# A change to a kernel

A Trainium2 kernel in raw Bass. Each change is traced through the code before it is run; then its result is given, and at the end why.

## The kernel

This version passes the check below. Parts that the changes do not touch are left out, as marked.

~~~python
from contextlib import ExitStack
import numpy as np
import concourse.bass as bass
from concourse import mybir
F32 = mybir.dt.float32
F16 = mybir.dt.float16
I32 = mybir.dt.int32
I8 = mybir.dt.int8
ALU = mybir.AluOpType
ACT = mybir.ActivationFunctionType
AX = mybir.AxisListType
ALL_MAX = bass.bass_isa.ReduceOp.max
P = 128
QUAD = 32
BANK = 512
# ... lines 16 to 19 left out
BLOCK = 64
# ... lines 21 to 25 left out
LEVELS = len(NF4) - 1
# ... lines 27 to 45 left out
        self.sem, self.base, self.off = sem, 0, 0
# ... lines 47 to 53 left out
def layer(nc, x, wq, bq, wk, bk, wv, bv, w1, w2, w3, out):
    TOK, E = x.shape[-2:]
    FF = w1.shape[0]
    HD = QUAD
    HEADS = E // HD
    C = E // P
    T = TOK // P
    SB = TOK // BANK
    ST_BLOCK = BANK // P
    FT = FF // P
    REST = FF - FT * P
    NB = E // BLOCK
    HALVES = E // BANK
    GROUP = 2
# ... lines 68 to 71 left out
    with ExitStack() as whole:
        def sem(name):
            return whole.enter_context(nc.semaphore(name))
        def keep(name, shape, dt=F32):
            return whole.enter_context(nc.sbuf_tensor(name, shape, dt))
        bank = whole.enter_context(nc.psum_tensor("bank", [P, 8, BANK], F32))
        ident = keep("ident", [P, P])
# ... lines 79 to 103 left out
        with nc.Block() as block:
            @block.sync
            def _(sp):
                both(attend_sync, feed_sync, sp)
            @block.gpsimd
            def _(pool):
                both(attend_gpsimd, feed_gpsimd, pool)
            @block.vector
            def _(dve):
                both(attend_vector, feed_vector, dve)
            @block.scalar
            def _(act):
                both(attend_scalar, feed_scalar, act)
            @block.tensor
            def _(pe):
                both(attend_tensor, feed_tensor, pe)
def attention(nc, g):
    C, T, E, NB, FT, REST, HEADS, HD, ST_BLOCK = (g[k] for k in "C T E NB FT REST HEADS HD ST_BLOCK".split())
    bank, ident, sem = g["bank"], g["ident"], g["sem"]
# ... lines 123 to 131 left out
    with ExitStack() as mine:
        def sb(name, shape, dt=F32):
            return mine.enter_context(nc.sbuf_tensor(name, shape, dt))
        wT_hi = sb("wT_hi", [P, 3, C, E], F16)
# ... lines 136 to 138 left out
        LOADS = 8
# ... lines 140 to 146 left out
        TURN = 6
        w_in = [[sem(f"w_in{m}_{k}") for k in range(LOADS)] for m in range(3)]
# ... lines 149 to 155 left out
        w_turned = sem("w_turned")
        w_hi_done = sem("w_hi_done")
        w_lo_done = sem("w_lo_done")
# ... lines 159 to 167 left out
        held = sem("held")
        def load_x(sp, n, slot):
            sp.dma_start(x_nat[:, slot], x_dram[bass.ds(n * P, P), :]).then_inc(x_in[slot], 16)
        def load_res(sp, n):
            sp.dma_start(x_res[:], x_dram[bass.ds(n * P, P), :]).then_inc(res_in, 16)
        def moments(dve, rows, part, mv, ve, ready):
            for h in range(2):
                last = nc.vector.bn_stats(part[:, h], rows[:, h * BANK:(h + 1) * BANK])
            seq.mark(last)
            seq.wait(dve)
            dve.sem_inc(held, 1)
# ... lines 179 to 181 left out
        def norm_stats(dve, n, slot, loaded):
            dve.wait_ge(x_in[slot], 16 * loaded)
# ... lines 184 to 187 left out
        def norm_apply(dve, n, slot):
            dve.wait_ge(rstd_ready, n + 1)
            nc.vector.tensor_scalar(x_nat[:, slot], x_nat[:, slot], mean_var[:, 0:1], rstd[:, 0:1],
                                    ALU.subtract, ALU.mult).then_inc(normed, 1)
        def turn(rows, done):
            for h in range(2):
                for c in range(4 * h, 4 * h + 4):
                    last = nc.tensor.transpose(bank[:, TURN + h, (c % 4) * P:(c % 4 + 1) * P], rows[:, c * P:(c + 1) * P], ident[:])
                last.then_inc(done, 1)
        def split_hi(act, n, hi, turned, hi_done):
            for h in range(2):
                act.wait_ge(turned, 2 * n + h + 1)
                nc.scalar.activation(hi[:, 4 * h:4 * h + 4].rearrange("p c s -> p (c s)"), bank[:, TURN + h],
                                     ACT.Copy, scale=X_SCALE).then_inc(hi_done, 1)
        def split_lo(dve, n, lo, hi, hi_done, lo_done):
            for h in range(2):
                dve.wait_ge(hi_done, 2 * n + h + 1)
                nc.vector.scalar_tensor_tensor(lo[:, 4 * h:4 * h + 4].rearrange("p c s -> p (c s)"), bank[:, TURN + h], X_SCALE,
                                               hi[:, 4 * h:4 * h + 4].rearrange("p c s -> p (c s)"),
                                               ALU.mult, ALU.subtract).then_inc(lo_done, 1)
        RING = 4
        FILLS = C * 2
        PART = C // LOADS
# ... lines 211 to 213 left out
        with (nc.sbuf_tensor("w_raw1", [P, C, E], F32) as w_raw1, nc.sbuf_tensor("w_raw2", [P, C, E], F32) as w_raw2,
# ... lines 215 to 218 left out
            def _(sp):
                for m in range(3):
                    rows = w_qkv[m].rearrange("(t p) d -> p t d", p=P)
                    for k in range(LOADS):
                        part = slice(k * PART, (k + 1) * PART)
                        sp.dma_start(w_raw[m][:, part], rows[:, part]).then_inc(w_in[m][k], 16)
                sp.wait_ge(w_turned, FILLS)
                load_x(sp, 0, 0)
                load_x(sp, 1, 1)
                for m in range(3):
                    sp.dma_start(bias[:, m], b_qkv[m].rearrange("(o n) -> o n", o=1).to_broadcast([P, E])).then_inc(bias_in, 16)
            @block.gpsimd
            def _(pool):
                pool.memset(ident[:], 0.0).then_inc(consts_set, 1)
# ... lines 233 to 247 left out
            def _(dve):
                def look(m, k):
                    dve.wait_ge(w_in[m][k], 16)
# ... lines 251 to 270 left out
                for m in range(3):
                    dve.wait_ge(scale_set, m + 1)
                    for f in range(FILLS):
                        n = m * FILLS + f
                        c, half = f // 2, f % 2
                        dst = (slice(None), m, c, slice(half * BANK, half * BANK + BANK))
                        dve.wait_ge(w_hi_done, n + 1)
                        nc.vector.scalar_tensor_tensor(wT_lo[dst], bank[:, n % RING], w_scale[:, m:m + 1], wT_hi[dst],
                                                       ALU.mult, ALU.subtract).then_inc(w_lo_done, 1)
# ... lines 280 to 288 left out
                dve.wait_ge(lo_looked, 3 * C)
                nc.vector.tensor_reduce(lo_sum[:, 0:1], lo_sums[:], AX.X, ALU.max).then_inc(lo_sum_ready, 1)
            @block.scalar
            def _(act):
                def look_at_lo(q):
                    act.wait_ge(w_lo_done, 2 * q + 2)
# ... lines 295 to 298 left out
                for m in range(3):
                    act.wait_ge(scale_set, m + 1)
                    for f in range(FILLS):
                        n = m * FILLS + f
                        c, half = f // 2, f % 2
                        act.wait_ge(w_turned, n + 1)
                        nc.scalar.activation(wT_hi[:, m, c, half * BANK:half * BANK + BANK], bank[:, n % RING],
                                             ACT.Copy, scale=w_scale[:, m:m + 1]).then_inc(w_hi_done, 1)
# ... lines 307 to 311 left out
            def _(pe):
                pe.wait_ge(consts_set, 5 + LEVELS)
                for m in range(3):
                    for k in range(LOADS):
                        pe.wait_ge(w_in[m][k], 16)
                    for f in range(FILLS):
                        n = m * FILLS + f
                        c, half = f // 2, f % 2
                        if n >= RING:
                            pe.wait_ge(w_lo_done, n - RING + 1)
                        for j in range(BANK // P):
                            t = half * (BANK // P) + j
                            last = nc.tensor.transpose(bank[:, n % RING, j * P:(j + 1) * P],
                                                       w_raw[m][:, t, c * P:(c + 1) * P], ident[:])
                        last.then_inc(w_turned, 1)
# ... lines 327 to 369 left out
        PROJ_RING = 4
# ... lines 371 to 383 left out
        def middle_steps(eng, step, feed):
# ... lines 385 to 388 left out
            step(T - 1, 1, None, normalize=False, feed=feed)
        def last_steps(step, feed):
            step(T, 0, None, project=False, normalize=False, feed=feed)
            step(T + 1, 1, None, project=False, normalize=False, attend=False, feed=feed)
        IN_LOOP = (5, 4)
        assert FT == 2 + 3 * LOOP + 1 and REST
        def looks(n, u, it):
# ... lines 396 to 398 left out
            tiles = {0: (0,), 1: (1,), T - 2: (FT - 1, FT)}.get(n, ())
            return [(tile, m, tile * 3 + m, P if tile < FT else REST) for tile in tiles for m in range(3)]
        def sync(sp, feed):
            def load_ff(tile, m, j, rows):
                first = tile * P
                sp.wait_ge(absmax_done, j + 1)
                if m == 2:
                    sp.sem_inc(held, 1)
                if m < 2:
                    sp.dma_start(ff_raw[0:rows], (w1, w2)[m][bass.ds(first, rows), :]).then_inc(ff_in, 16)
                else:
                    sp.dma_start(ff_raw[:, 0:C * rows].rearrange("p (t h) -> p t h", t=C),
                                 w3.rearrange("(t p) h -> p t h", p=P)[:, :, bass.ds(first, rows)]).then_inc(ff_in, 16)
            def step(n, u, it, project=True, normalize=True, attend=True, end=True, feed=None):
                todo = looks(n, u, it)
                if normalize and not (it is None and n + 2 >= T):
# ... lines 415 to 421 left out
                if feed and attend and not project:
# ... lines 423 to 426 left out
                    sp.wait_ge(x2_out, 32 * (T - ST_BLOCK + 1))
# ... lines 428 to 440 left out
                if end:
                    sp.wait_ge(x2_lo_done, 2 * n)
                    sp.sem_inc(held, 1)
                    for dram, part in ((x2_hi_dram, x2_hi), (x2_lo_dram, x2_lo)):
                        sp.dma_start(dram[bass.ds((n - 2) * P, P), :], part[:].rearrange("p c s -> p (c s)")).then_inc(x2_out, 16)
# ... lines 446 to 448 left out
            sp.sem_inc(x2_out, 32)
            all_steps(sp, step, feed)
            sp.wait_ge(x1_out, 16 * T)
            sp.wait_ge(x2_out, 32 * (T + 1))
# ... lines 453 to 469 left out
        def vector(dve, feed):
            def evacuate(n, u, m, h):
                i = 2 * m + h
                cols = slice(h * BANK, (h + 1) * BANK)
                dve.wait_ge(projected, 6 * n + i + 1)
                nc.vector.scalar_tensor_tensor(qkv[:, m, cols], bank[:, (6 * u + i) % PROJ_RING], un_scale[:, m:m + 1],
                                               bias[:, m, cols], ALU.mult, ALU.add).then_inc(evacuated, 1)
            def look_at(tile, m, j, rows):
                dve.wait_ge(ff_in, 16 * (j + 1))
                if m < 2:
                    part, blocks = slice(0, rows), NB
                else:
                    part, blocks = slice(0, P), C * rows // BLOCK
                if rows == P:
                    to = absmax[:].rearrange("p t m b -> p (t m b)")[:, bass.ds(j * NB, NB)]
                else:
                    to = absmax[part, tile, m, 0:NB] if m < 2 else absmax[:, tile, m, 0::P // rows]
                nc.vector.tensor_reduce(to, ff_raw[part, 0:blocks * BLOCK].rearrange("p (b e) -> p b e", e=BLOCK),
                                        AX.X, ALU.max, apply_absolute_value=True).then_inc(absmax_done, 1)
            def step(n, u, it, project=True, normalize=True, attend=True, end=True, feed=None):
# ... lines 490 to 525 left out
                if attend:
# ... lines 527 to 529 left out
                    nc.vector.tensor_tensor(probs[:], scores, row_max[:].unsqueeze(2).to_broadcast([P, QUAD, HEADS]),
                                            ALU.subtract).then_inc(centered, 1)
                    if feed:
                        next(feed)
                if end:
                    dve.wait_ge(rstd2_ready, n - 1)
                    dve.wait_ge(x1_out, 16 * (n - 1))
                    nc.vector.tensor_scalar(x_res[:], x_res[:], mean_var2[:, 0:1], rstd2[:, 0:1],
                                            ALU.subtract, ALU.mult).then_inc(normed2, 1)
# ... lines 539 to 576 left out
                if it is not None or n + 2 < T:
# ... lines 578 to 583 left out
            dve.sem_inc(absmax_done, 1)
            dve.sem_inc(x2_lo_done, 2)
            dve.wait_ge(consts_set, 5 + LEVELS)
# ... lines 587 to 590 left out
        def scalar(act, feed):
            def place(diag, compact, done):
                for rows in quadrants:
                    last = nc.scalar.activation(diag[rows, :, rows], compact[rows].rearrange("p (t h) -> p t h", h=HEADS), ACT.Copy)
                last.then_inc(done, 1)
# ... lines 596 to 625 left out
        def tensor(pe, feed):
            def project_one(n, u, it, m, with_lo, between=None):
                for h in range(2):
                    i = 2 * m + h
                    to = bank[:, (6 * u + i) % PROJ_RING]
                    cols = slice(h * BANK, (h + 1) * BANK)
# ... lines 632 to 634 left out
                    for c in range(C):
                        passes.append((xT_hi[:, u, c], wT_hi[:, m, c, cols]))
                        if with_lo:
                            passes.append((xT_hi[:, u, c], wT_lo[:, m, c, cols]))
                        passes.append((xT_lo[:, u, c], wT_hi[:, m, c, cols]))
                    skip = len(passes) * 2 // 3 if with_lo else len(passes) // 2
                    slots = 2 * len(passes) - skip
                    for j, (x, w) in enumerate(passes):
                        ins = nc.tensor.matmul(to, x, w, start=j == 0, stop=j == len(passes) - 1)
                        if j == len(passes) - 1:
                            ins.then_inc(projected, 1)
                        slot = h * len(passes) + j - skip
                        if between and slot >= 0:
                            between(slot * QUAD // slots, (slot + 1) * QUAD // slots)
            def step(n, u, it, project=True, normalize=True, attend=True, end=True, feed=None,
                         with_lo=False):
                def score(first, last):
                    if first == 0:
# ... lines 653 to 656 left out
                    for t in range(first, last):
                        ins = nc.tensor.matmul(scores[:, t], q_diag[:, t], kT[:, t], start=True, stop=True)
                    if last == QUAD:
                        ins.then_inc(scores_done, 1)
                def mix(first, last):
                    if first == 0:
                        pe.wait_ge(p_placed, n)
                        pe.wait_ge(v_ready, n)
                    for t in range(first, last):
                        ins = nc.tensor.matmul(context[:, t], p_diag[:, t], vT[:, t], start=True, stop=True)
                    if last == QUAD:
# ... lines 668 to 671 left out
                elif attend:
                    score(0, QUAD)
                if normalize:
# ... lines 675 to 677 left out
                    turn(x_nat[:, 1 - u], x_turned)
                if project:
                    project_one(n, u, it, 1, with_lo)
                if end:
# ... lines 682 to 686 left out
                    turn(x_res[:], x2_turned)
                if project:
                    project_one(n, u, it, 2, with_lo, mix if attend else None)
                elif attend:
# ... lines 691 to 705 left out
            last_steps(step, feed)
        return sync, gpsimd, vector, scalar, tensor, ff_raw, x1_out, x2_out
def feed_forward(nc, g):
    C, T, E, NB, FT, REST, SB, HALVES, GROUP, ST_BLOCK = (g[k] for k in "C T E NB FT REST SB HALVES GROUP ST_BLOCK".split())
    bank, ident, sem = g["bank"], g["ident"], g["sem"]
    absmax, compare_bias, power = (g[k] for k in "absmax compare_bias power".split())
    top, top_all, pow2, inv_pow2, w_scale, un_scale = (g[k] for k in "top top_all pow2 inv_pow2 w_scale un_scale".split())
# ... lines 713 to 719 stand in the diff
    WINDOWS = 6
    STEP_STARTS = (0, 17, 34, 50, 66, 78, 6 * LEVELS)
    with ExitStack() as mine:
# ... lines 723 to 738 stand in the diff
        acc = sb("acc", [P, T, E])
        spare = g["ff_raw"]
        squares = spare[:, 0:(FT + 1) * 2 * NB].rearrange("p (t m b) -> p t m b", m=2, b=NB)
        norms = spare[:, (FT + 1) * 2 * NB:][:, 0:(FT + 1) * 2].rearrange("p (t m) -> p t m", m=2)
        norm_prod = spare[:, (FT + 1) * 2 * (NB + 1):][:, 0:FT + 1]
        seq = Count(sem("scale_seq"))
        inv_ready = sem("inv_ready")
        ff_max = sem("ff_max")
        ff_max_all = sem("ff_max_all")
        ff_floor = sem("ff_floor")
        ff_root = sem("ff_root")
# ... lines 750 to 764 stand in the diff
        hidden_done = [sem("hidden_done0"), sem("hidden_done1")]
        h_hi_done = sem("h_hi_done")
        h_lo_done = [sem("h_lo_done0"), sem("h_lo_done1")]
        down_read = [sem("down_read0"), sem("down_read1")]
        down_done = [sem("down_done0"), sem("down_done1")]
# ... lines 770 to 776 stand in the diff
            m, ahead = UNIT[v]
            rows, cols = rows_of(m, size)
            if size == P:
                part = table[:].rearrange("p t m b -> p (t m b)")[:, bass.ds((r * 2 + ahead) * (3 * NB) + m * NB, NB)]
            else:
                part = table[0:rows, r * 2 + ahead, m, 0:NB] if m < 2 else table[:, r * 2 + ahead, m, 0::P // size]
            return part.unsqueeze(2).to_broadcast([rows, cols // BLOCK, BLOCK])
        def rounds(eng, body):
            with eng.Fori(0, ROUNDS - 2) as r:
                body(r, FULL)
            body(ROUNDS - 2, (P, P, P, REST))
            body(ROUNDS - 1, (P, REST, 0, 0))
        def size_of(v, sizes):
            return sizes[UNIT[v][1]] if v < len(UNIT) else 0
        def steps_of(w, sizes):
            steps = [divmod(at, LEVELS) for at in range(STEP_STARTS[w], STEP_STARTS[w + 1])]
            return [(AHEAD + v, k) for v, k in steps if size_of(AHEAD + v, sizes)]
        FULL = (P, P, P, P)
        first_units = [[(v, k) for k in range(LEVELS)] for v in range(AHEAD)]
        def portion(steps, i, n):
# ... lines 797 to 825 stand in the diff
                    if w + 1 < WINDOWS and size_of(v, sizes):
# ... lines 827 to 832 stand in the diff
                    sp.dma_start(part[:, tiles].rearrange("p t c s -> p t (c s)"),
                                 dram.rearrange("(t p) f -> p t f", p=P)[:, tiles]).then_inc(x2_in[b], 16)
            for v in range(2):
                load(0, v, P)
            yield
            load_tokens(0)
            yield
            load(0, 2, P)
# ... lines 841 to 852 stand in the diff
        def gpsimd(pool):
# ... lines 854 to 868 stand in the diff
                pool.wait_ge(h_hi_done, tile * SB + sb_ + 1)
                nc.gpsimd.tensor_tensor(hT_lo[0:rows, p, cols], hidden[0:rows, par], hT_hi[0:rows, p, cols],
# ... lines 871 to 877 stand in the diff
                    v = AHEAD + w
                    if w + 1 < WINDOWS and size_of(v + 1, sizes):
# ... lines 880 to 885 stand in the diff
                            times_absmax(r, v, size_of(v, sizes))
                        hidden_lo(r, w // 2, w % 2 * 2 + 1, sizes[w // 2])
# ... lines 888 to 893 stand in the diff
            pool.wait_ge(ff_max, 1)
            nc.gpsimd.partition_all_reduce(top_all[:], top[:], P, ALL_MAX).then_inc(ff_max_all, 1)
            pool.wait_ge(inv_ready, 1)
            divide(0, 0, P)
            pool.wait_ge(ff_floor, 1)
            nc.gpsimd.tensor_tensor(top_all[:, 3:4], pow2[:, 3:4], power[:, 1:2], ALU.pow).then_inc(ff_root, 1)
            divide(0, 1, P)
            yield
# ... lines 902 to 910 stand in the diff
            def compare(r, steps, sizes):
                for v, k in steps:
                    size = size_of(v, sizes)
                    rows, cols = rows_of(UNIT[v][0], size)
                    unit = r * 6 + v
# ... lines 916 to 930 stand in the diff
                act.wait_ge(h_lo_done[par], tile * 2 + sb_ // 2 + 1)
                nc.scalar.activation(hidden[0:rows, par], bank[0:rows, GATE + par], ACT.Silu,
                                     scale=un_scale[0:rows, 0:1]).then_inc(silu_done, 1)
            def hidden_hi(r, p, sb_, rows):
                tile, par = r * 2 + p, sb_ % 2
                act.wait_ge(hidden_done[par], tile * 2 + sb_ // 2 + 2)
                nc.scalar.activation(hT_hi[0:rows, p, sb_ * BANK:(sb_ + 1) * BANK], hidden[0:rows, par], ACT.Copy).then_inc(h_hi_done, 1)
            def drain(r, st):
                act.wait_ge(down_done[1], r * T + st + 1)
                act.wait_ge(summed, r * T + st + 1)
                nc.scalar.activation(down_part[:, st % 2], down_bank(st, 1), ACT.Copy,
                                     scale=un_scale[:, 2:3]).then_inc(down_read[1], 1)
            def body(r, sizes):
                for w in range(WINDOWS):
                    v = AHEAD + w
                    steps, turn = steps_of(w, sizes), size_of(v - 1, sizes)
                    if w < 4:
                        compare(r, portion(steps, 0, 4), sizes)
                        if w > 0:
                            hidden_hi(r, (w - 1) // 2, (w - 1) % 2 * 2 + 1, sizes[(w - 1) // 2])
# ... lines 951 to 957 stand in the diff
                        silu(r, w // 2, w % 2 * 2 + 1, sizes[w // 2])
                        continue
                    tiles = T // 2
                    for i in range(tiles):
                        compare(r, portion(steps, i, tiles), sizes)
                        if w == 4 and i == 1:
# ... lines 964 to 970 stand in the diff
            yield
            compare(0, first_units[0][5:7], FULL)
            yield
            compare(0, first_units[0][7:9], FULL)
# ... lines 975 to 984 stand in the diff
            for b in range(SB):
                tiles = slice(b * ST_BLOCK, (b + 1) * ST_BLOCK)
                act.dma_start(acc[:, tiles], x1_dram.rearrange("(t p) e -> p t e", p=P)[:, tiles]).then_inc(acc_in, 16)
            compare(0, first_units[2][6:], FULL)
            rounds(act, body)
        def vector(dve):
            V = nc.vector
            def sum_steps(r, steps, sizes):
                for v, k in steps:
                    rows, cols = rows_of(UNIT[v][0], size_of(v, sizes))
                    unit = r * 6 + v
                    total = bank[0:rows, SUM:SUM + 2].rearrange("p b n -> p (b n)")[:, 0:cols]
                    dve.wait_ge(sign_set, unit * LEVELS + k + 1)
                    part = signs[0:rows, ring(v, k), 0:cols]
                    dve.wait_ge(sign_used, unit * LEVELS + SIGN_RING + k)
                    if k == 0:
                        V.tensor_scalar(total, part, HALF_STEP[0], None, ALU.mult).then_inc(sign_used, 1)
# ... lines 1002 to 1019 stand in the diff
                if rows == P:
                    dve.wait_ge(up_done, tile * SB + sb_ + 1)
                up = bank[0:rows, UP + par] if rows == P else bank[rows:2 * rows, GATE + par]
                V.scalar_tensor_tensor(hidden[0:rows, par], up, un_scale[0:rows, 1:2], hidden[0:rows, par],
                                       ALU.mult, ALU.mult).then_inc(hidden_done[par], 1)
            def then(ins):
                seq.mark(ins)
                seq.wait(dve)
            def look_at_scales():
                for m in range(3):
                    then(V.tensor_reduce(top[:, m:m + 1], absmax[:, :, m], AX.XY, ALU.max))
                then(V.tensor_tensor(squares, absmax[:, :, 0:2], absmax[:, :, 0:2], ALU.mult))
                then(V.tensor_reduce(norms, squares, AX.X, ALU.add))
                then(V.tensor_tensor(norm_prod, norms[:, :, 0], norms[:, :, 1], ALU.mult))
                V.tensor_reduce(top[:, 3:4], norm_prod, AX.X, ALU.max).then_inc(ff_max, 1)
            def invert(first, last):
                tiles = slice(first, last)
                V.reciprocal(inv_absmax[:, tiles], inv_absmax[:, tiles]).then_inc(inv_ready, 1)
            def first_reciprocals():
                then(V.tensor_scalar(inv_absmax[:], absmax[:], TINY, None, ALU.max))
                invert(0, 2)
            def floor_scales():
                dve.wait_ge(ff_max_all, 1)
                V.tensor_scalar(pow2[:], top_all[:], TINY, None, ALU.max).then_inc(ff_floor, 1)
            def set_scales():
                dve.wait_ge(ff_root, 1)
                then(V.tensor_copy(pow2[:, 3:4], top_all[:, 3:4]))
                then(V.tensor_scalar(pow2[:].bitcast(I32), pow2[:].bitcast(I32), EXPONENT_BITS, None, ALU.bitwise_and))
                then(V.reciprocal(inv_pow2[:], pow2[:]))
                then(V.tensor_scalar(w_scale[:, 0:3], inv_pow2[:, 0:3], 2.0 ** 14, None, ALU.mult))
                for m in range(3):
                    last = V.tensor_scalar(absmax[:, :, m], absmax[:, :, m], w_scale[:, m:m + 1], None, ALU.mult)
                last.then_inc(scaled, 1)
            def set_un_scales():
                then(V.tensor_scalar(un_scale[:, 0:2], pow2[:, 0:2], 2.0 ** -14 / X_SCALE, None, ALU.mult))
                then(V.tensor_scalar(un_scale[:, 1:2], un_scale[:, 1:2], inv_pow2[:, 3:4], 2.0 ** -2, ALU.mult, ALU.mult))
                then(V.tensor_scalar(un_scale[:, 2:3], pow2[:, 2:3], pow2[:, 3:4], 2.0 ** (2 - 14), ALU.mult, ALU.mult))
            def add_down(r, st):
                dve.wait_ge(acc_in, 16 * SB)
                dve.wait_ge(down_done[0], r * T + st + 1)
                V.scalar_tensor_tensor(acc[:, st, 0:BANK], down_bank(st, 0), un_scale[:, 2:3], acc[:, st, 0:BANK],
# ... lines 1061 to 1073 stand in the diff
                    tiles = T // 2
# ... lines 1075 to 1087 stand in the diff
            yield
            floor_scales()
            yield
            set_scales()
            sum_steps(0, first_units[0][:3], FULL)
            yield
            set_un_scales()
            sum_steps(0, first_units[0][3:6], FULL)
            invert(2, FT // 2)
            yield
            sum_steps(0, first_units[0][6:8], FULL)
            yield
            yield
            invert(FT // 2, FT + 1)
            sum_steps(0, first_units[0][8:], FULL)
# ... lines 1103 to 1131 stand in the diff
                pe.wait_ge(x2_in[sb_], 32)
                pe.wait_ge(hidden_done[par], tile * 2 + sb_ // 2 + 1)
                if p == 0 and sb_ < 2:
                    for h in range(HALVES):
                        pe.wait_ge(down_read[h], r * T + 1 + sb_)
                if rows < P:
                    products = ((0, GATE, gate_done, 2 * rows),)
                else:
                    products = ((0, GATE, gate_done, P), (1, UP, up_done, P))
# ... lines 1141 to 1147 stand in the diff
                        nc.tensor.matmul(dst, hi, x2T_hi[:, toks, c], start=c == 0, stop=False)
                        nc.tensor.matmul(dst, hi, x2T_lo[:, toks, c], start=False, stop=False)
                        last = nc.tensor.matmul(dst, lo, x2T_hi[:, toks, c], start=False, stop=c == C - 1)
                    last.then_inc(done, 1)
            def down(r, st, rows):
                toks = slice(st * P, (st + 1) * P)
# ... lines 1154 to 1164 stand in the diff
                        nc.tensor.matmul(dst, hT_hi[k, p, toks], w3T_hi[k, p, cols], start=p == 0, stop=False)
                        nc.tensor.matmul(dst, hT_hi[k, p, toks], w3T_lo[k, p, cols], start=False, stop=False)
# ... lines 1167 to 1191 stand in the diff
        "L0_ffn_w1", "L0_ffn_w2", "L0_ffn_w3"]
def kernel(**inputs):
    import concourse.bacc as bacc
    from concourse.bass_utils import run_bass_kernel_spmd
    nc = bacc.Bacc("TRN2", target_bir_lowering=False, num_devices=1)
    arrays, args = {}, []
    for name in _INS:
# ... lines 1199 to 1206 left out
~~~

## The check

Each version is built for the chip and then run in the instruction-level simulator with its race detector on. The run must end, and the outputs must be finite and agree with the reference within bounds. A version can fail by a data race, a semaphore race, a deadlock, NaN or inf, wrong values, a read of memory that it has not written, or a refusal by the build. The simulator fills memory that was never written with NaN and refuses most reads of bytes that still belong to an earlier tile.

## Change 1, to the kernel above

~~~diff
--- before.py
+++ after.py
@@ -713,7 +713,9 @@
     x1_dram, x2_hi_dram, x2_lo_dram, out = (g[k] for k in "x1_dram x2_hi_dram x2_lo_dram out".split())
     w1, w2, w3 = g["w1"], g["w2"], g["w3"]
     out_dram = out.rearrange("a s e -> (a s) e")
-    SUM, GATE, UP, TURN = 0, 2, 4, 6
+    SUM, GATE, UP, DOWN = 0, 2, 4, 6
+    DOWN_SETS = ((DOWN, DOWN + 1), (GATE, UP), (GATE + 1, UP + 1))
+    SLOTS = 3
     ROUNDS = (FT + 1) // GROUP
     UNIT = ((0, 0), (1, 0), (0, 1), (1, 1), (2, 0), (2, 1), (0, 2), (1, 2), (0, 3))
     AHEAD = 3
@@ -723,16 +725,16 @@
         def sb(name, shape, dt=F32):
             return mine.enter_context(nc.sbuf_tensor(name, shape, dt))
         inv_absmax = sb("inv_absmax", [P, FT + 1, 3, NB])
-        codes = sb("codes", [P, 2, E])
         w12T_hi = sb("w12T_hi", [P, 2, 2, C, P], F16)
         w12T_lo = sb("w12T_lo", [P, 2, 2, C, P], F16)
         w3T_hi = sb("w3T_hi", [P, 2, E], F16)
         w3T_lo = sb("w3T_lo", [P, 2, E], F16)
         hT_hi = sb("hT_hi", [P, 2, SB * BANK], F16)
         hidden = sb("hidden", [P, 2, BANK])
-        w_nat = sb("w_nat", [P, 2, E])
+        hT_lo = sb("hT_lo", [P, 2, SB * BANK], F16)
         signs = sb("signs", [P, SIGN_RING, E], I8)
-        hT_lo = sb("hT_lo", [P, 2, SB * BANK], F16)
+        w_nat = sb("w_nat", [P, SLOTS, E])
+        half = sb("half", [P, 2, E], F16)
         down_part = sb("down_part", [P, 2, BANK])
         x2T_hi = sb("x2T_hi", [P, T, C, P], F16)
         x2T_lo = sb("x2T_lo", [P, T, C, P], F16)
@@ -750,15 +752,15 @@
         scaled = sem("scaled")
         x2_in = [sem(f"x2_in{b}") for b in range(SB)]
         acc_in = sem("acc_in")
-        w_in = [sem("ffw_in0"), sem("ffw_in1")]
+        w_in = [sem(f"ffw_in{i}") for i in range(SLOTS)]
         divided = sem("divided")
         held = sem("held3")
         sign_set = sem("sign_set")
         sign_used = sem("sign_used")
         rounded = sem("rounded")
-        w_turned = sem("ffw_turned")
-        w_hi_done = sem("ffw_hi_done")
-        w_lo_done = sem("ffw_lo_done")
+        half_hi_done = sem("half_hi_done")
+        half_lo_done = sem("half_lo_done")
+        w_ready = sem("ffw_ready")
         gate_done = sem("gate_done")
         up_done = sem("up_done")
         silu_done = sem("silu_done")
@@ -770,7 +772,7 @@
         summed = sem("summed")
         stored = sem("stored")
         def down_bank(st, h):
-            return bank[:, (GATE, UP)[h] + st % 2]
+            return bank[:, DOWN_SETS[st % 3][h]]
         def rows_of(m, size):
             return (size, E) if m < 2 else (P, C * size)
         def per_block(table, r, v, size):
@@ -797,29 +799,50 @@
             return steps[i * len(steps) // n:(i + 1) * len(steps) // n]
         def ring(v, k):
             return (LEVELS * v + k) % SIGN_RING
-        def split_parts(w12T, w3T, m, par, h, size):
-            if m == 1 and size < P:
-                return (w12T[:, par, 0, 4 * h:4 * h + 4, size:2 * size],
-                        bank[:, TURN + h].rearrange("p (c s) -> p c s", s=P)[:, :, 0:size])
-            if m < 2:
-                return (w12T[:, par, m, 4 * h:4 * h + 4, 0:size],
-                        bank[:, TURN + h].rearrange("p (c s) -> p c s", s=P)[:, :, 0:size])
-            return w3T[0:size, par, h * BANK:(h + 1) * BANK], bank[0:size, TURN + h]
+        def part_of(tensor, v, size, slot):
+            m, _ = UNIT[v]
+            rows, cols = rows_of(m, size)
+            if m < 2 or size == P:
+                return tensor[0:rows, slot]
+            return tensor[:, slot].rearrange("p (t h) -> p t h", t=C)[:, :, 0:size]
+        def codes_of(v, size):
+            m, _ = UNIT[v]
+            rows, cols = rows_of(m, size)
+            if m < 2 or size == P:
+                return w_nat[0:rows, v % SLOTS]
+            return w_nat[:, v % SLOTS, 0:cols].rearrange("p (t h) -> p t h", t=C)
         def sync(sp):
             def load(r, v, size):
                 m, ahead = UNIT[v]
                 rows, cols = rows_of(m, size)
-                unit, slot = r * 6 + v, v % 2
+                unit, slot = r * 6 + v, v % SLOTS
                 first = (r * 2 + ahead) * P
-                if v >= 2:
-                    sp.wait_ge(sign_set, (unit - 1) * LEVELS)
-                    if m == 2:
-                        sp.sem_inc(held, 1)
+                if v >= SLOTS:
+                    sp.wait_ge(half_lo_done, unit - SLOTS + 1)
+                    sp.sem_inc(held, 1)
                 if m < 2:
                     sp.dma_start(w_nat[0:rows, slot], (w1, w2)[m][bass.ds(first, rows), :]).then_inc(w_in[slot], 16)
                 else:
                     sp.dma_start(w_nat[:, slot, 0:cols].rearrange("p (t h) -> p t h", t=C),
                                  w3.rearrange("(t p) h -> p t h", p=P)[:, :, bass.ds(first, size)]).then_inc(w_in[slot], 16)
+            def turn(r, v, size):
+                m, ahead = UNIT[v]
+                rows, par, unit = rows_of(m, size)[0], ahead % 2, r * 6 + v
+                if m < 2:
+                    if v >= AHEAD:
+                        sp.wait_ge(hidden_done[1], (r * 2 + ahead - 2) * 2 + 3)
+                        sp.sem_inc(held, 1)
+                    first = size if m == 1 and size < P else 0
+                    to = [w[:, par, 0 if first else m, :, first:first + size] for w in (w12T_hi, w12T_lo)]
+                else:
+                    for h in range(HALVES):
+                        sp.wait_ge(down_read[h], r * T + 3)
+                        sp.sem_inc(held, 1)
+                    to = [w[:, par].rearrange("p (c s) -> p c s", s=P) for w in (w3T_hi, w3T_lo)]
+                for i, done in enumerate((half_hi_done, half_lo_done)):
+                    sp.wait_ge(done, unit + 1)
+                    sp.sem_inc(held, 1)
+                    sp.dma_start_transpose(to[i], half[0:rows, i]).then_inc(w_ready, 16)
             def body(r, sizes):
                 for w in range(WINDOWS):
                     v = AHEAD + 1 + w
@@ -827,6 +850,8 @@
                         load(r, v, size_of(v, sizes))
                     elif w + 1 == WINDOWS and sizes[3]:
                         load(r + 1, AHEAD, sizes[3])
+                    if size_of(AHEAD + w - 1, sizes):
+                        turn(r, AHEAD + w - 1, size_of(AHEAD + w - 1, sizes))
             def load_tokens(b):
                 tiles = slice(b * ST_BLOCK, (b + 1) * ST_BLOCK)
                 for part, dram in ((x2T_hi, x2_hi_dram), (x2T_lo, x2_lo_dram)):
@@ -841,12 +866,14 @@
             for b in range(1, SB - 1):
                 load_tokens(b)
             yield
+            turn(0, 0, P)
             load(0, 3, P)
             yield
             load_tokens(SB - 1)
+            turn(0, 1, P)
             rounds(sp, body)
             for st in range(T):
-                sp.wait_ge(down_read[0], (ROUNDS - 1) * T + st + 3)
+                sp.wait_ge(down_read[0], (ROUNDS - 1) * T + st + 4)
                 sp.wait_ge(summed, (ROUNDS - 1) * T + st + 1 + 2)
                 sp.dma_start(out_dram[st * P:(st + 1) * P, :], acc[:, st]).then_inc(stored, 16)
             sp.wait_ge(stored, 16 * T)
@@ -854,15 +881,19 @@
             def divide(r, v, size):
                 m, _ = UNIT[v]
                 rows, cols = rows_of(m, size)
-                slot = v % 2
-                pool.wait_ge(w_in[slot], (r * 3 + v // 2 + 1) * 16)
+                slot = v % SLOTS
+                pool.wait_ge(w_in[slot], (r * (6 // SLOTS) + v // SLOTS + 1) * 16)
                 part = w_nat[0:rows, slot, 0:cols].rearrange("p (b e) -> p b e", e=BLOCK)
                 nc.gpsimd.tensor_tensor(part, part, per_block(inv_absmax, r, v, size), ALU.mult).then_inc(divided, 1)
             def times_absmax(r, v, size):
                 rows, cols = rows_of(UNIT[v][0], size)
                 pool.wait_ge(sign_used, (r * 6 + v + 1) * LEVELS + SIGN_RING)
-                part = codes[0:rows, v % 2, 0:cols].rearrange("p (b e) -> p b e", e=BLOCK)
+                part = w_nat[0:rows, v % SLOTS, 0:cols].rearrange("p (b e) -> p b e", e=BLOCK)
                 nc.gpsimd.tensor_tensor(part, part, per_block(absmax, r, v, size), ALU.mult).then_inc(rounded, 1)
+            def low_half(r, v, size):
+                pool.wait_ge(half_hi_done, r * 6 + v + 1)
+                nc.gpsimd.tensor_tensor(part_of(half, v, size, 1), codes_of(v, size), part_of(half, v, size, 0),
+                                        ALU.subtract).then_inc(half_lo_done, 1)
             def hidden_lo(r, p, sb_, rows):
                 tile, par = r * 2 + p, sb_ % 2
                 cols = slice(sb_ * BANK, (sb_ + 1) * BANK)
@@ -871,7 +902,7 @@
                                         ALU.subtract).then_inc(h_lo_done[par], 1)
             def add_down(r, st):
                 pool.wait_ge(acc_in, 16 * SB)
-                pool.wait_ge(down_read[1], r * T + st + 3)
+                pool.wait_ge(down_read[1], r * T + st + 4)
                 nc.gpsimd.tensor_tensor(acc[:, st, BANK:], acc[:, st, BANK:], down_part[:, st % 2], ALU.add).then_inc(summed, 1)
             def body(r, sizes):
                 for w in range(WINDOWS):
@@ -880,6 +911,8 @@
                         divide(r, v + 1, size_of(v + 1, sizes))
                     elif w + 1 == WINDOWS and sizes[3]:
                         divide(r + 1, AHEAD, sizes[3])
+                    if w < 4 and size_of(v - 1, sizes):
+                        low_half(r, v - 1, size_of(v - 1, sizes))
                     if w < 4:
                         hidden_lo(r, w // 2, w % 2 * 2, sizes[w // 2])
                         if size_of(v, sizes):
@@ -888,6 +921,8 @@
                     else:
                         for i in range(T // 2):
                             add_down(r, (w - 4) * (T // 2) + i)
+                            if i == T // 4 - 1 and size_of(v - 1, sizes):
+                                low_half(r, v - 1, size_of(v - 1, sizes))
                         if size_of(v, sizes):
                             times_absmax(r, v, size_of(v, sizes))
             pool.sem_inc(summed, 2)
@@ -902,9 +937,12 @@
             pool.wait_ge(scaled, 1)
             times_absmax(0, 0, P)
             yield
-            for v in range(1, AHEAD):
-                divide(0, v + 1, P)
-                times_absmax(0, v, P)
+            divide(0, 2, P)
+            low_half(0, 0, P)
+            times_absmax(0, 1, P)
+            divide(0, 3, P)
+            low_half(0, 1, P)
+            times_absmax(0, 2, P)
             pool.wait_ge(inv_ready, 3)
             rounds(pool, body)
         def scalar(act):
@@ -916,15 +954,14 @@
                     if k == 0:
                         act.wait_ge(divided, unit + 1)
                     act.wait_ge(sign_used, unit * LEVELS + k + 1)
-                    nc.scalar.activation(signs[0:rows, ring(v, k), 0:cols], w_nat[0:rows, v % 2, 0:cols], ACT.Sign,
+                    nc.scalar.activation(signs[0:rows, ring(v, k), 0:cols], w_nat[0:rows, v % SLOTS, 0:cols], ACT.Sign,
                                          scale=COMPARE[k][0], bias=compare_bias[0:rows, k:k + 1]).then_inc(sign_set, 1)
-            def turned_hi(r, v, size):
-                m, ahead = UNIT[v]
-                par = ahead % 2
-                for h in range(HALVES):
-                    act.wait_ge(w_turned, (r * 6 + v) * HALVES + h + 1)
-                    dst, src = split_parts(w12T_hi, w3T_hi, m, par, h, size)
-                    nc.scalar.activation(dst, src, ACT.Copy).then_inc(w_hi_done, 1)
+            def high_half(r, v, size):
+                unit = r * 6 + v
+                act.wait_ge(rounded, unit + 1)
+                if v > 0:
+                    act.wait_ge(w_ready, unit * 32)
+                nc.scalar.activation(part_of(half, v, size, 0), codes_of(v, size), ACT.Copy).then_inc(half_hi_done, 1)
             def silu(r, p, sb_, rows):
                 tile, par = r * 2 + p, sb_ % 2
                 act.wait_ge(gate_done, tile * SB + sb_ + 1)
@@ -951,7 +988,7 @@
                         compare(r, portion(steps, 1, 4), sizes)
                         silu(r, w // 2, w % 2 * 2, sizes[w // 2])
                         if turn:
-                            turned_hi(r, v - 1, turn)
+                            high_half(r, v - 1, turn)
                         compare(r, portion(steps, 2, 4), sizes)
                         hidden_hi(r, w // 2, w % 2 * 2, sizes[w // 2])
                         compare(r, portion(steps, 3, 4), sizes)
@@ -964,7 +1001,7 @@
                             hidden_hi(r, 1, SB - 1, sizes[1])
                         drain(r, (w - 4) * tiles + i)
                         if i == tiles // 2 - 1 and turn:
-                            turned_hi(r, v - 1, turn)
+                            high_half(r, v - 1, turn)
             compare(0, first_units[0][:2], FULL)
             yield
             compare(0, first_units[0][2:5], FULL)
@@ -975,10 +1012,10 @@
             yield
             compare(0, first_units[0][9:], FULL)
             compare(0, first_units[1][:8], FULL)
-            turned_hi(0, 0, P)
+            high_half(0, 0, P)
             compare(0, first_units[1][8:], FULL)
             yield
-            turned_hi(0, 1, P)
+            high_half(0, 1, P)
             compare(0, first_units[2][:6], FULL)
             act.wait_ge(g["x1_out"], 16 * T)
             act.wait_ge(g["x2_out"], 32 * (T + 1))
@@ -1002,18 +1039,8 @@
                         continue
                     to = total
                     if k == LEVELS - 1:
-                        to = codes[0:rows, v % 2, 0:cols]
-                        if v >= 2:
-                            dve.wait_ge(w_turned, (unit - 1) * HALVES)
+                        to = w_nat[0:rows, v % SLOTS, 0:cols]
                     V.scalar_tensor_tensor(to, part, HALF_STEP[k], total, ALU.mult, ALU.add).then_inc(sign_used, 1)
-            def turned_lo(r, v, size):
-                m, ahead = UNIT[v]
-                par = ahead % 2
-                for h in range(HALVES):
-                    dve.wait_ge(w_hi_done, (r * 6 + v) * HALVES + h + 1)
-                    hi, src = split_parts(w12T_hi, w3T_hi, m, par, h, size)
-                    lo, _ = split_parts(w12T_lo, w3T_lo, m, par, h, size)
-                    V.tensor_tensor(lo, src, hi, ALU.subtract).then_inc(w_lo_done, 1)
             def hidden_value(r, p, sb_, rows):
                 tile, par = r * 2 + p, sb_ % 2
                 dve.wait_ge(silu_done, tile * SB + sb_ + 1)
@@ -1061,13 +1088,10 @@
                                        ALU.mult, ALU.add).then_inc(down_read[0], 1)
             def body(r, sizes):
                 for w in range(WINDOWS):
-                    v = AHEAD + w
-                    steps, turn = steps_of(w, sizes), size_of(v - 1, sizes)
+                    steps = steps_of(w, sizes)
                     if w < 4:
                         sum_steps(r, portion(steps, 0, 2), sizes)
                         hidden_value(r, w // 2, w % 2 * 2, sizes[w // 2])
-                        if turn:
-                            turned_lo(r, v - 1, turn)
                         sum_steps(r, portion(steps, 1, 2), sizes)
                         hidden_value(r, w // 2, w % 2 * 2 + 1, sizes[w // 2])
                         continue
@@ -1075,13 +1099,11 @@
                     for i in range(tiles):
                         add_down(r, (w - 4) * tiles + i)
                         sum_steps(r, portion(steps, i, tiles), sizes)
-                        if i == tiles // 2 - 1 and turn:
-                            turned_lo(r, v - 1, turn)
             look_at_scales()
             for i in range(2):
                 dve.sem_inc(hidden_done[i], 1)
                 dve.sem_inc(h_lo_done[i], 1)
-                dve.sem_inc(down_read[i], 2)
+                dve.sem_inc(down_read[i], 3)
             dve.sem_inc(sign_used, SIGN_RING)
             yield
             first_reciprocals()
@@ -1103,29 +1125,13 @@
             yield
             sum_steps(0, first_units[1][:8], FULL)
             yield
-            turned_lo(0, 0, P)
             sum_steps(0, first_units[1][8:12], FULL)
             yield
             sum_steps(0, first_units[1][12:], FULL)
             yield
-            turned_lo(0, 1, P)
             sum_steps(0, first_units[2], FULL)
             rounds(dve, body)
         def tensor(pe):
-            def turn(r, v, size):
-                m, _ = UNIT[v]
-                unit, slot = r * 6 + v, v % 2
-                pe.wait_ge(rounded, unit + 1)
-                pe.wait_ge(w_lo_done, unit * HALVES)
-                for h in range(HALVES):
-                    for c in range(4 * h, 4 * h + 4):
-                        if m < 2:
-                            last = nc.tensor.transpose(bank[:, TURN + h, c % 4 * P:c % 4 * P + size],
-                                                       codes[0:size, slot, c * P:(c + 1) * P], ident[0:size, 0:size])
-                        else:
-                            last = nc.tensor.transpose(bank[0:size, TURN + h, c % 4 * P:(c % 4 + 1) * P],
-                                                       codes[:, slot, c * size:(c + 1) * size], ident[:])
-                    last.then_inc(w_turned, 1)
             def gate_up(r, p, sb_, rows):
                 tile, par = r * 2 + p, sb_ % 2
                 toks = slice(sb_ * ST_BLOCK, (sb_ + 1) * ST_BLOCK)
@@ -1141,7 +1147,7 @@
                 for m, to, done, outs in products:
                     if sb_ == 0:
                         units = 2 * p + m + 1 if rows == P else 2 * p + 2
-                        pe.wait_ge(w_lo_done, (r * 6 + units) * HALVES)
+                        pe.wait_ge(w_ready, (r * 6 + units) * 32)
                     dst = bank[0:outs, to + par]
                     for c in range(C):
                         hi, lo = w12T_hi[:, p, m, c, 0:outs], w12T_lo[:, p, m, c, 0:outs]
@@ -1154,11 +1160,14 @@
                 if st % ST_BLOCK == 0:
                     sb_ = st // ST_BLOCK
                     pe.wait_ge(h_lo_done[sb_ % 2], (r * 2 + 1) * 2 + sb_ // 2 + 2)
-                if st < 2:
-                    pe.wait_ge(hidden_done[st], (r * 2 + 1) * 2 + 3)
+                if st in (1, 2):
+                    pe.wait_ge(hidden_done[st - 1], (r * 2 + 1) * 2 + 3)
                 for h in range(HALVES):
                     cols = slice(h * BANK, (h + 1) * BANK)
-                    pe.wait_ge(down_read[h], r * T + st + 1)
+                    if st >= 3:
+                        pe.wait_ge(down_read[h], r * T + st + 1)
+                    elif st == 0:
+                        pe.wait_ge(down_read[h], r * T + 3)
                     for p in range(GROUP):
                         k = slice(0, rows[p])
                         dst = down_bank(st, h)
@@ -1167,25 +1176,13 @@
                         last = nc.tensor.matmul(dst, hT_lo[k, p, toks], w3T_hi[k, p, cols], start=False, stop=p == GROUP - 1)
                     last.then_inc(down_done[h], 1)
             def body(r, sizes):
-                for w in range(WINDOWS):
-                    v = AHEAD - 1 + w
-                    size = size_of(v, sizes)
-                    if w < 4:
-                        gate_up(r, w // 2, w % 2 * 2, sizes[w // 2])
-                        if size:
-                            turn(r, v, size)
-                        gate_up(r, w // 2, w % 2 * 2 + 1, sizes[w // 2])
-                        continue
-                    if w == 4:
-                        pe.wait_ge(w_lo_done, (r * 6 + 6) * HALVES)
-                    for i in range(T // 2):
-                        down(r, (w - 4) * (T // 2) + i, sizes[0:GROUP])
-                        if i == T // 4 - 1 and size:
-                            turn(r, v, size)
-            turn(0, 0, P)
-            pe.wait_ge(w_lo_done, HALVES)
-            yield
-            turn(0, 1, P)
+                for w in range(4):
+                    gate_up(r, w // 2, w % 2 * 2, sizes[w // 2])
+                    gate_up(r, w // 2, w % 2 * 2 + 1, sizes[w // 2])
+                pe.wait_ge(w_ready, (r * 6 + 6) * 32)
+                for st in range(T):
+                    down(r, st, sizes[0:GROUP])
+            yield
             rounds(pe, body)
         return sync, gpsimd, vector, scalar, tensor
 _INS = ["L0_attn_hidden_states", "L0_attn_wq", "L0_attn_bq", "L0_attn_wk", "L0_attn_bk", "L0_attn_wv", "L0_attn_bv",
~~~

### Trace

1. Hunks, in order.
 - Constants: `TURN` becomes `DOWN` (banks 6, 7), and `DOWN_SETS` and `SLOTS = 3` are new.
 - Buffers: `codes` goes, `w_nat` has 3 slots, `half` [P, 2, E] fp16 is new, `hT_lo` moves up.
 - Semaphores: three `w_in`; `half_hi_done`, `half_lo_done`, `w_ready` replace the turned, hi and lo trio.
 - `down_bank` rotates by `st % 3`; `part_of` and `codes_of` replace `split_parts`.
 - SP: a new load wait, new `turn` with `dma_start_transpose`, output wait +4.
 - Pool: slot arithmetic, `low_half`, add_down wait +4, unrolled prologue.
 - ACT: `high_half` replaces `turned_hi`.
 - DVE: the last level writes into `w_nat`, `turned_lo` goes, `down_read` is seeded with 3.
 - PE: transposes go; waits on `w_ready` and `down_read` change.

2. Space, in bytes per partition with E=1024. `codes` frees 8192; the third slot adds 4096 and `half` adds 4096. The net is zero. Before `signs` the new order holds inv_absmax, w12T pair, w3T pair, hT_hi, hidden and hT_lo. Before `w_nat` the old order held the same list with `codes` in place of `hT_lo`, both 8192 bytes. So the boundary address is unchanged, and `down_part` also starts where it did. If these addresses are shared with attention buffers, the early-written block still starts at the same boundary. The last 8 KiB of that block, formerly `hT_lo`, is now written early by slot 2 and `half`. Which attention buffer lies under it is in lines left out.

3. Sizes. The printed strides `0::P // rows`, `bank[rows:2 * rows` and 64-wide blocks fit REST = 64. Two `hidden_done` counts per tile and parity mean SB=4, so T=16. FT is 2+3·LOOP+1, so odd; the short tile is the second of the last round.

4. Slots. A round advances six units, and 6 % 3 = 0, so the slot is the unit modulo 3. `divide` waits `(r * 2 + v // 3 + 1) * 16`: v=0 gives 16, v=3 gives 32, r=0 v=6 gives 48, as r=1 v=0 does. `load` of unit u waits `half_lo_done` ≥ u-2, so unit u-3 has passed `low_half`. That one waited `half_hi_done`, so ACT's read of the slot is finished too.

5. Can DVE overwrite `w_nat` while ACT still compares it? The last step waits `sign_set` ≥ unit·LEVELS+LEVELS, every compare of the unit. `times_absmax` then waits for all sums, and `high_half` waits `rounded` ≥ unit+1. The chain is unbroken.

6. Is `half` reused early? `high_half` waits `w_ready, unit * 32`, so both transposes of the previous unit have landed before slot 0 is written. `low_half` follows `half_hi_done` and inherits that. Could a later DMA's increments satisfy the wait? Unit u+1's transposes need `half_hi_done` ≥ u+2, which comes after ACT's own wait for unit u. Only whole multiples of 32 are awaited. The DMA page of the Trainium skill warns about two DMAs sharing a semaphore; here each wait needs the full total of both.

7. Destination overwrites by `turn`.
 - v=3, ahead 1: waits `hidden_done[1]` ≥ 4r+1. Seeded with 1 and rising 2 per tile, tile 2r-1 ends at 4r+1. Exact; r=0 meets the seed.
 - v=6, 7, ahead 2: 4r+3, the end of tile 2r. Exact.
 - v=2 has no such wait, though w12T[par 1, m 0] was read by tile 2r-1. SP waits for `half_hi_done` of unit 6r+2, which ACT issues after its earlier `silu` of tile 2r-1, sb 3, waited `gate_done`. All gate reads are therefore finished; PE matmuls complete in order.
 - m=2: `down_read[h]` ≥ rT+3 means every down read of round r-1 is finished, seed included.

8. Transpose shapes. For w1 and w2, `half[0:rows, i]` [rows, 1024] goes to [P, 8, rows]: block c lands at [:, c, :], the layout matmul reads. For short w2, first=64 is 128 bytes, aligned, and 64 rows is a multiple of 16. For w3, column t·128+h goes to w3T[h, t·128+p], as before. In the short w3 unit, columns 64 to 127 of each block hold values left by the full unit v=4, so they are written bytes. They land in rows 64 to 127, which `k = slice(0, rows[p])` never reads. The data is fp16, issued on SP, SBUF to SBUF; the Trainium skill's DMA page allows HWDGE, 2-byte types and an SBUF destination. All transposes are on one queue, so its two-stream corruption warning is not met.

9. PSUM. Stage st uses banks (6,7), (2,4), (3,5) by st % 3. For st ≥ 3 the wait rT+st+1 with seed 3 means stages up to st-3 are read. st=0 waits rT+3, the whole previous round including st=15 on banks 6, 7. st=1 and 2 wait `hidden_done[st - 1]` of tile 2r+1, which closes gate and up reads. The unchanged gate_up wait `r * T + 1 + sb_` looks suspicious with the new seed. For sb 0, banks 2 and 4 were last used by st=13, whose read brings 3+(r-1)·16+14 = rT+1. For sb 1, st=14 brings rT+2. Both match. `add_down` and the store at +4 equal seed 3 plus st+1.

10. Operands. `low_half` is a GpSimd tensor_tensor on SBUF only, fp32 and fp16 to fp16, a form `hidden_lo` already has. `high_half` is an SBUF Copy. Nothing puts GpSimd on PSUM.

11. Loop cycles. In window 0, load 4 needs `low_half(1)`, issued earlier by Pool; `low_half(2)` needs `high_half(2)`, which needs `rounded` from the prior window and unit 1's transposes. Window 1: load 5 needs `low_half(2)`, and unit 3 is rounded in window 0. Window 4: load 8 needs unit 5, handled in window 3; Pool's `low_half(6)` after add_down 3 meets ACT's `high_half(6)` after drain 3, and drain 4 needs only add_down up to 2. Window 5: the next round's load 3 needs unit 6. PE's wait for (6r+6)·32 depends on window 3 only. No cycle shows.

12. Prologue. `turn(0, 0, P)` on SP needs `low_half(0, 0)`, in Pool's last chunk after `divide(0, 2)`; load 2 is issued earlier, without a wait. `high_half(0, 0)` needs only `rounded` 1, from the chunk before. Previously SP waited there for compares of unit 1, so ACT must get that far anyway. The new edge is SP on Pool's last chunk. Where the chunks sit among attention's steps is partly left out; nothing printed makes Pool wait, ahead of `low_half(0, 0)`, for an SP transfer issued later. For the last chunk, `high_half(0, 1)` needs `turn(0, 0)`, and load 3 precedes `turn(0, 1)`: consistent.

13. Weighing: counts, banks and slots all agree. The riskiest new access is the transpose into w12T for v=2, closed by `act.wait_ge(gate_done, tile * SB + sb_ + 1)` ahead of `half_hi_done`. Residual risks are the prologue interleave and builder rules for the transpose. The forecast is a pass.

Verdict before the run: it passes the check (chance of passing: 75 in 100).

### Result

The version passed the check. It also gave the right result on a Trainium2 chip.

## Why change 1 passed

A near version read memory that it had not written, or went out of bounds:

~~~text
RuntimeError: Attempt to read data for sbuf tensor wT_hi (id: 23) accessed memory that's potentially conflicting with
  - w_nat (line 726, 
~~~

From that version to this one:

~~~diff
--- before.py
+++ after.py
@@ -726,5 +726,4 @@
             return mine.enter_context(nc.sbuf_tensor(name, shape, dt))
         inv_absmax = sb("inv_absmax", [P, FT + 1, 3, NB])
-        half = sb("half", [P, 2, E], F16)
         w12T_hi = sb("w12T_hi", [P, 2, 2, C, P], F16)
         w12T_lo = sb("w12T_lo", [P, 2, 2, C, P], F16)
@@ -733,7 +732,8 @@
         hT_hi = sb("hT_hi", [P, 2, SB * BANK], F16)
         hidden = sb("hidden", [P, 2, BANK])
+        hT_lo = sb("hT_lo", [P, 2, SB * BANK], F16)
+        signs = sb("signs", [P, SIGN_RING, E], I8)
         w_nat = sb("w_nat", [P, SLOTS, E])
-        signs = sb("signs", [P, SIGN_RING, E], I8)
-        hT_lo = sb("hT_lo", [P, 2, SB * BANK], F16)
+        half = sb("half", [P, 2, E], F16)
         down_part = sb("down_part", [P, 2, BANK])
         x2T_hi = sb("x2T_hi", [P, T, C, P], F16)
@@ -837,5 +837,5 @@
                 else:
                     for h in range(HALVES):
-                        sp.wait_ge(down_done[h], r * T + 1)
+                        sp.wait_ge(down_read[h], r * T + 3)
                         sp.sem_inc(held, 1)
                     to = [w[:, par].rearrange("p (c s) -> p c s", s=P) for w in (w3T_hi, w3T_lo)]
@@ -912,5 +912,5 @@
                     elif w + 1 == WINDOWS and sizes[3]:
                         divide(r + 1, AHEAD, sizes[3])
-                    if size_of(v - 1, sizes):
+                    if w < 4 and size_of(v - 1, sizes):
                         low_half(r, v - 1, size_of(v - 1, sizes))
                     if w < 4:
@@ -922,4 +922,6 @@
                         for i in range(T // 2):
                             add_down(r, (w - 4) * (T // 2) + i)
+                            if i == T // 4 - 1 and size_of(v - 1, sizes):
+                                low_half(r, v - 1, size_of(v - 1, sizes))
                         if size_of(v, sizes):
                             times_absmax(r, v, size_of(v, sizes))
~~~

The easy break is the address of `w_nat`. Feed-forward runs interleaved with attention through `feed`, and its buffers can lie over attention's. The first chunk loads `w_nat` with no wait before slot reuse.

The near version's message names the pair: a read of `wT_hi` met bytes claimed by `w_nat`. The reader is likely a projection matmul.

Counted from the printed shapes, `wT_hi` takes 3·8·1024·2 = 49152 bytes per partition. In the near order `w_nat` followed `inv_absmax` plus 40960 bytes: `half` 4096, the w12T pair 16384, the w3T pair 8192, `hT_hi` 8192, `hidden` 4096. Here `half` is gone from the front and `hT_lo` (8192) follows `hidden`. `signs` therefore starts at `inv_absmax` plus 45056, exactly where `w_nat` began in the kernel before the change, where `codes` (8192) supplied that space. `w_nat` now lies beyond `signs`.

If both groups share a base (likely, partly left out), 45056 clears `wT_hi` once FT+1 is at least 22; FT is not printed. The line that keeps it right is `hT_lo = sb("hT_lo", [P, 2, SB * BANK], F16)` ahead of `signs`: a buffer written late takes the overlap. The rule, from the message, is that bytes an attention tensor still needs may not be claimed by another.

The trace in hindsight. The forecast was right. Step 2 decided it: the boundary before `signs` is unchanged. It did not name `wT_hi` and left open the last 8 KiB, now slot 2 and `half`; the result settles that only for the path that ran. Step 13 instead ranked the v=2 transpose as riskiest.

Step 3 is false in "FT is 2+3·LOOP+1, so odd": that is 3·(LOOP+1), odd only for even LOOP. Oddness comes from `body(ROUNDS - 1, (P, REST, 0, 0))`. "REST = 64" there was a guess; 32 fits the same slices, and step 8's `first=64` rests on it. Recounts of steps 4, 7, 9 and 11 hold.

The prologue doubt in step 12 and the transpose legality doubt in step 13 are settled, the latter by the chip too.

To carry over. When on-chip buffers that overlay an earlier phase are reordered or added, add up the bytes ahead of each buffer written early and compare with what the earlier phase still reads.
